# A change to a kernel

A Trainium2 kernel in raw Bass. Each change is traced through the code before it is run; then its result is given, and at the end why.

## The inputs

The reference program's inputs, by name, type and shape:

~~~text
x: float32 [4, 512, 128]
ctx_1024: float32 [4, 154, 128]
mask_SxS2_bk1: bool [512, 154]
mask_BxS2_bf0: bool [4, 154]
L0_attn_W_q: float32 [128, 128]
L0_attn_b_q: float32 [128]
L0_attn_W_k: float32 [128, 128]
L0_attn_b_k: float32 [128]
L0_attn_W_v: float32 [128, 128]
L0_attn_b_v: float32 [128]
L0_attn_W_o: float32 [128, 128]
L0_attn_b_o: float32 [128]
L0_xattn_Wq: float32 [128, 128]
L0_xattn_bq: float32 [128]
L0_xattn_Wk: float32 [128, 128]
L0_xattn_bk: float32 [128]
L0_xattn_Wv: float32 [128, 128]
L0_xattn_bv: float32 [128]
L0_xattn_Wo: float32 [128, 128]
L0_xattn_bo: float32 [128]
L0_ffn_Wg: float32 [8, 128]
L0_ffn_W1: float32 [8, 128, 512]
L0_ffn_b1: float32 [8, 512]
L0_ffn_W2: float32 [8, 512, 128]
L0_ffn_b2: float32 [8, 128]
L1_attn_Wq: float32 [128, 128]
L1_attn_bq: float32 [128]
L1_attn_Wk: float32 [128, 128]
L1_attn_bk: float32 [128]
L1_attn_Wv: float32 [128, 128]
L1_attn_bv: float32 [128]
L1_attn_Wo: float32 [128, 128]
L1_attn_bo: float32 [128]
L1_attn_rel_k: float32 [257, 8]
L1_attn_rel_v: float32 [257, 8]
L1_xattn_Wq: float32 [128, 128]
L1_xattn_bq: float32 [128]
L1_xattn_Wk: float32 [128, 128]
L1_xattn_bk: float32 [128]
L1_xattn_Wv: float32 [128, 128]
L1_xattn_bv: float32 [128]
L1_xattn_Wo: float32 [128, 128]
L1_xattn_bo: float32 [128]
L1_ffn_g1: float32 [128]
L1_ffn_g2: float32 [128]
L1_ffn_wq: float32 [128, 1024]
L1_ffn_wk: float32 [128, 256]
L1_ffn_wv: float32 [128, 256]
L1_ffn_wo: float32 [1024, 128]
L1_ffn_router_w: float32 [128, 8]
L1_ffn_router_b: float32 [8]
L1_ffn_w1: float32 [8, 128, 256]
L1_ffn_w2: float32 [8, 128, 256]
L1_ffn_w3: float32 [8, 256, 128]
~~~

## The kernel

This version passes the check below. Parts that the changes do not touch are left out, as marked.

~~~python
from contextlib import ExitStack
import concourse.bass as bass
from concourse import mybir
ALU = mybir.AluOpType
ACT = mybir.ActivationFunctionType
AX = mybir.AxisListType
F32 = mybir.dt.float32
BF16 = mybir.dt.bfloat16
P = 128
B = 4
S = 512
NT = S // P
# ... lines 13 to 19 left out
GR = P // NG4
# ... lines 21 to 35 left out
HQ, HKV, KD = 16, 4, 64
NG = HQ // HKV
NU = S // DK
# ... lines 39 to 46 left out
COLB = ["A_bq", "B_bq", "B_bk", "D_bq", "D_bk", "E_bq", "E_bk"]
# ... lines 48 to 54 left out
        self.parts = []
# ... lines 56 to 69 left out
def decoder(nc, t, out, last="G"):
# ... lines 71 to 73 left out
    with ctx:
# ... lines 75 to 78 left out
        ps = ctx.enter_context(nc.psum_tensor("ps", [P, 8, 512], F32))
# ... lines 80 to 87 left out
        cpick = sb("cpick", [P, 2, P], BF16)
        cmask = sb("cmask", [P, 2, P], BF16)
# ... lines 90 to 125 left out
        xn = sb("xn", [P, NT, P])
# ... lines 127 to 136 left out
        q_t = sb("q_t", [P, S])
        tmp = sb("tmp", [P, S])
# ... lines 139 to 152 left out
        def cut(n):
            used[0] += n
            assert used[0] <= ARENA, used[0]
            return arena[:, used[0] - n:used[0]]
# ... lines 157 to 164 left out
        SH = [{n: sem(f"s_{n}{i}") for n in ("x", "ctx", "xn", "var", "root", "tr", "xT", "ch", "wo")} for i in range(2)]
        NLN = (3, NX3)
        NNORM = (3, [0, 1, 2, 3][NX3])
        NWO = (2, 1 + (NX3 > 0))
        DH = dict(A=(0, 0), B=(0, 1), C=(0, 2), E=(1, 0), F=(1, 1), G=(1, 2))
        s_aq, s_akv, s_aqr, s_akvr, s_akvp, s_abd, s_aout, s_aao, s_aT, s_aTc = map(sem, (
# ... lines 171 to 173 left out
        XA["B"] = XA["E"] = {n: sem(f"s_x_{n}") for n in (
                "kv", "kt", "vrep", "kbd", "vs", "qp", "qt", "mask", "sc", "top", "mt", "mT", "mTc", "st", "exp", "acc", "sum", "pv", "o")}
# ... lines 176 to 179 left out
        TX = dict(kt=cut(KP), kbd=cut(HG * KP), vs=cut(NPER * P), vrep=cut(NPER * P), bmask=cut(NT * KP // 2),
                  top=cut(NT * H), kcol=cut(NPER), gate=cut(NT), open=cut(NT), r=cut(S), kt4=cut(S), v4=cut(S))
        X_KEEP = used[0]
        TX.update(**{f"pt{z}{g}": cut(S) for z in range(2) for g in range(NG4)})
        X_END = used[0]
        xin = cut(NT * P).rearrange("p (i n) -> p i n", i=NT)
# ... lines 186 to 192 left out
        TA = dict(qf=cut(S), kf=cut(S), v1=cut(NT * AW), bd=cut(AW), den=cut(NT * H), ao=cut(S))
        amask_in, kmask_in = (cut(NT * KS).bitcast(mybir.dt.int32).rearrange("p (t k) -> p t k", k=KS) for _ in range(2))
        causal_in = cut(4 * P).rearrange("p (a n) -> p a n", n=P)
        assert used[0] <= X_END
        used[0] = X_END + NT * P
        TX.update(**{f"acc{g}": cut(S) for g in range(NG4)})
        assert used[0] <= ARENA - E1 * P
        used[0] = X_END + NT * P
        xmask_in = cut(2 * KP).rearrange("p (t k) -> p t k", k=KP)
        selw = cut(NPER * P // 2).bitcast(BF16).rearrange("p (j c) -> p j c", c=P)
        assert used[0] <= ARENA - E1 * P
        def turn(k, b, per=NLN):
            if k == "D":
                return 0, B * per[0] + b
            ph, g = DH[k]
            return ph, b * per[ph] + g
        FILL = dict(A=(8, 0), B=(14, 0), C=(14, 0), D=(14, 0), E=(14, 6), F=(24, 0), G=(14, 0))
        def pe_transpose(pe, b, k, src=xn):
            ph, at = turn(k, b)
            s = SH[ph]
            for _ in range(0 if k == "G" and b + 1 < B else FILL[k][0]):
                nc.tensor.matmul(ps[:, FILL[k][1], :].rearrange("p (a n) -> p a n", a=NT), identb[:, :],
                                 identb[:, :].unsqueeze(1).to_broadcast([P, NT, P]), start=True, stop=True)
            for i in range(NT):
                pe.wait_ge(s["xn"], at * NT + i + 1)
                ins = nc.tensor.transpose(ps[:, 0, i * P:(i + 1) * P], src[:, i, :], c["ident"])
            ins.then_inc(s["tr"], 1)
            pe.wait_ge(s["xT"], at + 1)
        def act_transpose(act, b, k):
            ph, at = turn(k, b)
            act.wait_ge(SH[ph]["tr"], at + 1)
            nc.scalar.copy(xnT[:, :], ps[:, 0, :]).then_inc(SH[ph]["xT"], 1)
        def dve_norm(dve, ch, b, k, keep=None, src=x, dst=xn):
            ph, at = turn(k, b, NNORM)
            s = SH[ph]
            landed = []
            for i in range(NT):
                if ch.parts and i % 2 == 0:
                    ch.wait(ch.parts[i // 2])
                landed.append(ch.mark(nc.vector.bn_stats(stats[:, i, :], src[:, i, :])))
            ch.parts = []
# ... lines 234 to 240 left out
            if k == "F":
# ... lines 242 to 244 left out
            dve.wait_ge(s["root"], at + 1)
            ch(nc.vector.reciprocal(rstd[:, 0:n], root[:, 0:n]))
            for i in range(NT):
                ins = nc.vector.tensor_scalar(dst[:, i, :], src[:, i, :], mv[:, i, 0:1], rstd[:, i:i + 1],
                                        ALU.subtract, ALU.mult)
                if keep is None:
                    ins.then_inc(s["xn"], 1)
            if keep is not None:
                keep(ins)
        def act_root(act, b, k, then=None):
            ph, at = turn(k, b, NNORM)
# ... lines 256 to 258 left out
            act.wait_ge(SH[ph]["var"], at + 1)
# ... lines 260 to 263 left out
        def pe_project(pe, b, ph, g, wo):
            for i in range(NT):
                nc.tensor.matmul(ps[:, OB[ph, g], i * P:(i + 1) * P], aoT[:, i * P:(i + 1) * P], wo,
                                 start=False, stop=True, skip_group_check=True).then_inc(SH[ph]["wo"], 1)
        def pe_bias(ph, g, bo):
            nc.tensor.matmul(ps[:, OB[ph, g], :].rearrange("p (i n) -> p i n", i=NT), c["ones"][0:1, :],
                             row[bo][0:1, :].unsqueeze(1).to_broadcast([1, NT, P]), start=True, stop=False,
                             skip_group_check=True)
        def dve_residual(dve, ch, b, ph, g, src=x, dst=x):
            dve.wait_ge(SH[ph]["wo"], b * NWO[ph] * NT + (g + 1) * NT)
# ... lines 274 to 305 left out
                ins = nc.tensor.transpose(ps[:, 1, i * P:(i + 1) * P], TA["ao"][:, i * P:(i + 1) * P], c["ident"])
# ... lines 307 to 309 left out
        def act_A(act, b):
# ... lines 311 to 314 left out
            nc.scalar.activation(q_t[:, :], ps[:, 1, :], ACT.Relu, bias=colb[:, 0:1]).then_inc(s_aqr, 1)
            act.wait_ge(s_aT, b + 1)
            nc.scalar.copy(aoT[:, :], ps[:, 1, :]).then_inc(s_aTc, 1)
        def dve_A(dve, ch, b):
# ... lines 319 to 337 left out
            nc.vector.tensor_tensor(TA["qf"], q_t[:, :], dec_row[:, :], ALU.mult).then_inc(s_abd, 1)
# ... lines 339 to 348 left out
                nc.vector.tensor_tensor(TA["ao"][:, i * P:(i + 1) * P].rearrange("p (h e) -> p h e", h=H),
                                        o[:, i, 0:P].rearrange("p (h e) -> p h e", h=H),
                                        den[:, i, :].unsqueeze(2).to_broadcast([P, H, DK]), ALU.mult).then_inc(s_aao, 1)
# ... lines 352 to 374 left out
        def pe_X(pe, b, k):
# ... lines 376 to 383 left out
            def scores(n):
# ... lines 385 to 388 left out
                for g in range(NG4):
                    rows = slice(GR * g, GR * (g + 1))
                    ins = nc.tensor.matmul(ps[:, bank + g, 0:2 * KP], q_t[rows, i * P:(i + 1) * P],
                                           kbd_h[rows, 2 * hp:2 * hp + 2, :, :], start=True, stop=k0 == KS,
                                           skip_group_check=True, tile_position=(GR * g, 0))
# ... lines 394 to 398 left out
                ins.then_inc(s["sc"], 1)
            def keys(j):
                for g in range(NG4):
                    n = NG4 * j + g
                    if n >= NXP:
                        pe.wait_ge(s["exp"], both(k, b) * NPER * NG4 + n - NXP + 1)
                    rows = slice(GR * g, GR * (g + 1))
                    nc.tensor.matmul(ps[:, n % NXP, :], kbd[rows, j * P:(j + 1) * P], q_t[rows, :], start=True, stop=False,
                                     skip_group_check=True, tile_position=(GR * g, 0))
            def shift(j):
                for g in range(NG4):
                    rows = slice(GR * g, GR * (g + 1))
                    nc.tensor.matmul(ps[:, (NG4 * j + g) % NXP, :], sel[rows, j, :], mT[rows, :], start=False, stop=False,
                                     skip_group_check=True, tile_position=(GR * g, 0))
            def hide(j):
                for g in range(NG4):
# ... lines 415 to 417 left out
                    else:
                        ins = nc.tensor.matmul(o[:, 0:KP], identb[:, :], xmaskT[:, j, :], start=False, stop=True,
                                               skip_group_check=True)
                    ins.then_inc(s["st"], 1)
            def values(j):
                for g in range(NG4):
                    if j < NPER - 1:
                        pe.wait_ge(s["exp"], both(k, b) * NPER * NG4 + NG4 * j + g + 1)
                    cols = slice(GR * g, GR * (g + 1))
                    ins = nc.tensor.matmul(ps[cols, XV, :], vs[:, j, cols], TX[f"pt{j % 2}{g}"],
                                           start=(j == 0), stop=(j == NPER - 1), skip_group_check=True,
                                           tile_position=(0, GR * g))
                ins.then_inc(s["pv"], 1)
            def sums():
                for j in (0, NPER - 1):
                    for g in range(NG4):
                        if j == 0:
                            pe.wait_ge(s["acc"], both(k, b) * NACC + NACC - NG4 + g + 1)
                        else:
                            pe.wait_ge(s["exp"], both(k, b) * NPER * NG4 + NG4 * j + g + 1)
                        ins = nc.tensor.matmul(ps[GR * g:GR * (g + 1), XS, :], vmask[:, j, :],
                                         TX[f"pt{j % 2}{g}"] if j else TX[f"acc{g}"], start=(j == 0), stop=(j == NPER - 1),
                                         skip_group_check=True, tile_position=(0, GR * g))
                ins.then_inc(s["sum"], 1)
# ... lines 442 to 467 left out
            for i in range(NT):
                pe.wait_ge(s["o"], both(k, b) * NT + i + 1)
                nc.tensor.matmul(ps[:, OB[DH[k][0], 1], i * P:(i + 1) * P], aoT[:, i * P:(i + 1) * P], w[k + "_o"],
                                 start=False, stop=True, skip_group_check=True).then_inc(SH[DH[k][0]]["wo"], 1)
# ... lines 472 to 477 left out
        def act_X(act, b, k):
# ... lines 479 to 485 left out
            nc.scalar.activation(q_t[:, :], ps[:, 4, :], ACT.Identity, bias=colb[:, qb:qb + 1]).then_inc(s["qt"], 1)
# ... lines 487 to 490 left out
            nc.scalar.copy(mT[:, :], ps[:, 4, :]).then_inc(s["mTc"], 1)
            if k == "B":
                act.wait_ge(s_flipped, NPER + 5)
            for n in range(NPER * NG4):
                j, g = n // NG4, n % NG4
                if j >= 2:
                    act.wait_ge(s["pv"], both(k, b) * NPER + j - 1)
                    act.wait_ge(s["acc"], both(k, b) * NACC + NG4 * max(j - 3, 0) + g + 1)
                act.wait_ge(s["st"], both(k, b) * NPER * NG4 + n + 1)
                nc.scalar.activation(TX[f"pt{j % 2}{g}"], ps[:, n % NXP, :], ACT.Exp, scale=scale,
                                     bias=kcol[:, b, j:j + 1] if k == "B" else pcol[:, j:j + 1]).then_inc(s["exp"], 1)
# ... lines 502 to 508 left out
        def dve_X(dve, ch, b, k):
# ... lines 510 to 518 left out
            for n in range(NXH):
                i, hp, bank = n // 2, n % 2, 4 * (n % 2)
                dve.wait_ge(s["sc"], both(k, b) * NXH + n + 1)
                nc.vector.tensor_reduce(top_x[:, i, :, 2 * hp:2 * hp + 2],
                                        ps[:, bank:bank + NG4, 0:2 * KP].rearrange("p g (h k) -> p g h k", h=2)[:, :, :, 0:KS],
                                        AX.X, ALU.max).then_inc(s["top"], 1)
# ... lines 525 to 530 left out
            for j in range(1, NPER - 1):
                for g in range(NG4):
                    dve.wait_ge(s["exp"], both(k, b) * NPER * NG4 + NG4 * j + g + 1)
# ... lines 534 to 537 left out
            dve.wait_ge(s["sum"], both(k, b) + 1)
# ... lines 539 to 541 left out
            for i in range(NT):
# ... lines 543 to 545 left out
                if i == 0:
                    dve.wait_ge(s["pv"], both(k, b) * NPER + NPER)
                nc.vector.tensor_tensor(aoT[:, part[i]], ps[:, XV, part[i]], r[:, part[i]], ALU.mult).then_inc(s["o"], 1)
            if k == "B":
                ph = DH[k][0]
                dve.wait_ge(SH[ph]["wo"], b * NWO[ph] * NT + 2 * NT)
# ... lines 552 to 571 left out
        def dve_first(ch, logits, best, oh, done=None, then=None):
# ... lines 573 to 601 left out
        def pe_masks(pe):
            pe.wait_ge(SH[0]["xn"], turn("B", 0)[1] * NT + 1)
# ... lines 604 to 625 left out
        def act_masks(act):
            for j in (0, 2, 4):
                act.wait_ge(s_flip, j + 1)
                nc.scalar.copy(amaskT[:, j, :], ps[:, 2 + j, :]).then_inc(s_flipped, 1)
            act.wait_ge(s_flip, NPER + 1)
            nc.scalar.copy(sel[:, 0:4, :].rearrange("p a n -> p (a n)"), ps[:, 0, :]).then_inc(s_flipped, 1)
# ... lines 632 to 641 left out
        def pool_prepare(pool):
# ... lines 643 to 649 left out
            nc.gpsimd.tensor_copy(cmask[:, :, :], causal_in[:, 2:4, :]).then_inc(s_mask, 1)
        def dve_prepare(dve):
            dve.wait_ge(s_const[1], 16 * len(GROUPS[1]))
            nc.vector.tensor_reduce(pcol[:, :], vmask[:, :, :], AX.X, ALU.max).then_inc(s_prep, 1)
# ... lines 654 to 739 left out
        def act_C(act):
            nc.scalar.activation(warm[:, 18:19], c["ones"][:, 0:1], ACT.Gelu)
            act.wait_ge(SC["table"], 1)
            for s in range(NS):
# ... lines 744 to 747 left out
                for j in range(NC1):
                    nc.scalar.activation(TC[f"h{s % 2}"][:, j * P:(j + 1) * P], ps[:, 2 + s % 2, j * P:(j + 1) * P], ACT.Gelu,
                                         bias=colb[:, bass.ds(e * NC1 + (len(COLB) + j), 1)]).then_inc(SC["hs"], 1)
# ... lines 751 to 772 left out
        def dve_C(dve, ch):
# ... lines 774 to 779 left out
            def copy(s):
                dve.wait_ge(SC["tx"], s + 1)
                if s >= 2:
                    dve.wait_ge(SC["h"], s - 1)
                V.tensor_copy(TC[f"xT{s % 2}"], ps[:, s % 2, 0:P]).then_inc(SC["xt"], 1)
# ... lines 785 to 833 left out
        QD = NU // 2
# ... lines 835 to 848 left out
        nmax = sb("nmax", [P, NU])
        rsum = sb("rsum", [P, 2, NU])
        rinv = sb("rinv", [P, NU])
# ... lines 852 to 876 left out
        def act_D0(act, b):
# ... lines 878 to 886 left out
            nc.scalar.activation(TD0["kt"], ps[:, 2 + 3 * (b % 2), :], ACT.Identity, bias=colb[:, kb:kb + 1]).then_inc(SD["kt"], 1)
# ... lines 888 to 890 left out
        def dve_D0_norm(dve, ch, b):
            dve_C_add(dve, ch, b)
            if b:
                dve.wait_ge(SH[0]["tr"], turn("D", b)[1])
# ... lines 895 to 919 left out
        def sp_D0(sp, b):
            one = lambda a, b: a[b:b + 1].rearrange("o p n -> p (o n)")
            sp.wait_ge(SD["qt"], b * 2 + 2)
            sp.dma_start(one(q_s, b), q_t[:, :]).then_inc(SD["qsp"], 16)
# ... lines 924 to 944 left out
        def sp_D_other(sp, b, g, halves=(0, 1)):
            for z in halves:
                for h in range(4):
                    src = q_s[g:g + 1, (h * B + b) * DK:(h * B + b + 1) * DK, z * S // 2:(z + 1) * S // 2]
                    c0 = (4 * (g ^ z) + h) * QD
                    sp.dma_start((QI if b else QI0)[z * 64:(z + 1) * 64, c0:c0 + QD],
                                 src.rearrange("o d (i u) -> (o i) d u", i=DK)).then_inc(SD["ld"] if b else SDq[g // 2], 16)
        def sp_D_load(sp, b):
            one = lambda a: a[b:b + 1].rearrange("o p n -> p (o n)")
            sp.wait_ge(SD["a"], 5 * b + 1)
            if b >= 2:
                sp.wait_ge(SD["pv"], 4 * NW * (b - 1))
# ... lines 957 to 961 left out
        def sp_D_store(sp, b):
# ... lines 963 to 967 left out
            for c0 in range(2):
                pairs = lambda a, e: a[64:P, :].rearrange("p (g e n) -> p g e n", g=2 * 4, e=2)[:, :, e, :]
                sp.dma_start(pairs(dst, 1 - c0), pairs(Y2N, c0)).then_inc(SD["yst"], 16)
            sp.wait_ge(SD["yst"], 64 * (b + 1))
        def pe_D(pe):
            def scores(Q):
# ... lines 974 to 980 left out
                if Q >= 1:
                    pe.wait_ge(SD["exp"], 4 * Q - 1)
# ... lines 983 to 989 left out
                for par in range(2):
                    for z in range(2):
# ... lines 992 to 995 left out
                        nc.tensor.matmul(ps[:, (4 * Q + j) % 5, k0:k1], AI[b % 2][64 * z:64 * z + 64, par * NW + w, :],
                                         rk[64 * z:64 * z + 64, r0:r0 + k1 - k0], start=False, stop=True,
                                         skip_group_check=True).then_inc(SD["sc"], 1)
            def flip(Q, j):
                k = 4 * Q + j
                pe.wait_ge(SD["exp"], k + 1)
# ... lines 1002 to 1006 left out
            def values(Q):
                b, w = Q // NW, Q % NW
                q0 = 128 * (Q % 2)
                pe.wait_ge(SD["pta"], 2 * Q + 2)
                pe.wait_ge(SD["ptv"], 2 * Q + 2)
                if Q == 0:
                    pe.wait_ge(SD["ldv"], 16)
                    pe.wait_ge(SD["rv"], 2)
                if w == 0 and b >= 1:
                    pe.wait_ge(SD["yn"], 4 * b)
                elif Q % 2 == 0 and Q:
                    pe.wait_ge(SD["oex"], Q)
                for h in range(2):
                    for t in range(NT):
                        for g in range(4):
                            j0, j1 = 2 * h, 2 * h + 1
                            m = PT[:, Q % 2, j0, t * P + GW * (g ^ j0):t * P + GW * (g ^ j0) + 1]
                            step = S + GW * (g ^ j1) - GW * (g ^ j0)
                            nc.tensor.matmul(ps[GW * g:GW * (g + 1), OBK, q0 + 64 * h:q0 + 64 * h + 64],
                                             VT[b % 2][:, t * P + GW * g:t * P + GW * (g + 1)],
                                             bass.AP(m.tensor, m.offset, [list(m.ap[0]), [step, 2], [1, GW]]),
                                             start=(t == 0), stop=(t == NT - 1), skip_group_check=True,
                                             tile_position=(0, GW * g))
                near = [tiles_D(w, z) for z in range(2)]
                n = len(near[0])
                for par in range(2):
                    for t in range(n):
                        for x4 in range(4):
                            z, ih = x4 // 2, x4 % 2
                            j = 2 * par + z
                            u = unit_D(w, j)[0]
                            t0 = z * RVZ + (8 * u + S - P - P * near[z][t] - RV0) * DK + ih * GW
                            ins = nc.tensor.matmul(ps[GW * x4:GW * (x4 + 1), OBK, 256 + q0 + 64 * par:256 + q0 + 64 * par + 64],
                                                   rv[:, t0:t0 + GW],
                                                   PT[:, Q % 2, j, near[z][t] * P:(near[z][t] + 1) * P]
                                                   .rearrange("p (h i) -> p h i", h=H)[:, :, 4 * ih:4 * ih + 4],
                                                   start=(t == 0), stop=(t == n - 1), skip_group_check=True,
                                                   tile_position=(0, GW * x4))
                            if t == n - 1 and par == 1:
                                ins.then_inc(SD["pv"], 1)
# ... lines 1047 to 1058 left out
            def spread_other(b):
                pe.wait_ge(SD["ee"], 2 * b + 2)
                pe.wait_ge(SD["yn"], 4 * b + 1)
                for z in range(2):
                    nc.tensor.matmul(ps[64 * z:64 * z + 64, OBK, :], rmask[:, :], E2R[:, z * S:(z + 1) * S],
                                     start=True, stop=True, skip_group_check=True).then_inc(SD["r"], 1)
# ... lines 1065 to 1083 left out
        def act_D(act):
            def exp(k):
# ... lines 1086 to 1089 left out
                nc.scalar.activation(PB[k % 6], ps[:, k % 5, :], ACT.Exp, bias=nmax[:, u:u + 1],
                                     accum_out=rsum[:, b % 2, u:u + 1]).then_inc(SD["exp"], 1)
            def copy(k):
                Q, j = k // 4, k % 4
                act.wait_ge(SD["t"], k + 1)
                if Q >= 2:
                    act.wait_ge(SD["pv"], 4 * (Q - 1))
                if Q == 0:
                    act.wait_ge(SD["spill"], 48 * B)
                nc.scalar.copy(PT[:, Q % 2, j, :], ps[:, TB[0], :]).then_inc(SD["pta"], 1)
            def shift(b):
                act.wait_ge(SD["yn"], 4 * b + 4)
                nc.scalar.activation(Y2N, Y2N, ACT.Identity, bias=rvcol[:, 0:1]).then_inc(SD["y2"], 1)
# ... lines 1103 to 1118 left out
        def dve_D(dve):
            build_second(dve, 0)
            def top(k):
                dve.wait_ge(SD["sc"], k // 2 * 2 + 2)
                nc.vector.tensor_reduce(nmax[:, k % NU:k % NU + 1], ps[:, k % 5, :], AX.X, ALU.max, negate=True)\
                    .then_inc(SD["max"], 1)
            def copy(k):
                Q, j = k // 4, k % 4
                dve.wait_ge(SD["t"], k + 1)
                if Q >= 2:
                    dve.wait_ge(SD["pv"], 4 * (Q - 1))
                nc.vector.tensor_copy(PT[:, Q % 2, j, :], ps[:, TB[1], :]).then_inc(SD["ptv"], 1)
            def pick(Q):
                dve.wait_ge(SD["pv"], 4 * (Q + 1))
                if Q >= 2:
                    dve.wait_ge(SD["sum"], Q // 2)
# ... lines 1135 to 1141 left out
            def add(Q):
# ... lines 1143 to 1146 left out
                nc.vector.tensor_reduce(yraw.rearrange("p (a n) -> p a n", a=2)[:, :, w2 * 64:w2 * 64 + 64],
                                        picked.rearrange("p (a n h) -> p a n h", a=2, h=4), AX.X, ALU.add)\
                    .then_inc(SD["sum"], 1)
            def invert(b):
                dve.wait_ge(SD["exp"], NU * (b + 1))
                if b >= 1:
                    dve.wait_ge(SD["ee"], 2 * b)
                nc.vector.reciprocal(rinv[:, :], rsum[:, b % 2, :]).then_inc(SD["rin"], 1)
            def own(b):
                dve.wait_ge(SD["r"], 6 * b + 4)
                dve.wait_ge(SD["sum"], NW // 2 * (b + 1))
# ... lines 1158 to 1222 left out
        def pool_D(pool):
            def spread(b):
                pool.wait_ge(SD["ld"], LD * b)
                if b >= 2:
                    pool.wait_ge(SD["sc"], NU * (b - 1))
# ... lines 1228 to 1230 left out
            def expand(b):
# ... lines 1232 to 1234 left out
                nc.gpsimd.tensor_tensor(E1R.rearrange("p (u i) -> p u i", i=DK), rinv[:, :].unsqueeze(2).to_broadcast([P, NU, DK]),
                                        rmask[:, 0:64:DK].unsqueeze(1).to_broadcast([P, NU, DK]), ALU.mult).then_inc(SD["ee"], 1)
                b0 = c["block"][:, 0:1]
                nc.gpsimd.tensor_tensor(E2R.rearrange("p (z u h) -> p z u h", z=2, h=H),
                                        rinv[:, :].rearrange("p (u z) -> p z u", z=2).unsqueeze(3).to_broadcast([P, 2, QD, H]),
# ... lines 1240 to 1249 left out
        def sp_D1(sp, b):
            sp.dma_start(own4[:, b * S:(b + 1) * S], y1_s[b:b + 1].rearrange("o p n -> p (o n)")).then_inc(SD["ao"], 16)
            for g in range(B):
                for h in range(4):
                    src = y2_s[g:g + 1].rearrange("o (z d) (c h n) -> (o d) z c h n", d=DK, c=B, h=4)[:, :, b, h, :]
                    dst = other4[GW * g + DK * h:GW * g + DK * (h + 1), b * S:(b + 1) * S].rearrange("p (z n) -> p z n", n=QD)
                    sp.dma_start(dst, src).then_inc(SD["ao"], 16)
            sp.dma_start(x4[:, b * S:(b + 1) * S], x_s[b:b + 1].rearrange("o p n -> p (o n)")).then_inc(SD["ao"], 16)
            sp.wait_ge(SD["ao"], b * D1 + D1)
        def pe_D1(pe, b):
            pe_X_context(pe, b, "E")
            pe_bias(1, 0, "D_bo")
            pe.wait_ge(SD["at"], b * 2 + 2)
            pe_project(pe, b, 1, 0, w["D_o"])
        def pool_D1(pool, b):
            pool.wait_ge(SD["ao"], b * D1 + D1)
            for z in range(2):
                own = own4[:, bass.ds(b * S, S)].rearrange("p (w r z i) -> p z i r w", w=NW, r=2, z=2)[:, z]
                other = other4[:, bass.ds(b * S, S)].rearrange("p (z i r w) -> p z i r w", z=2, i=DK, r=2)[:, z]
                nc.gpsimd.tensor_tensor(by_unit(aoT, z), own, other, ALU.add).then_inc(SD["at"], 1)
        def dve_D1(dve, ch, b):
            dve_X_values(dve, b, "E")
            dve_residual(dve, ch, b, 1, 0, src=x4[:, bass.ds(b * S, S)].rearrange("p (i n) -> p i n", i=NT))
        SF = {n: sem("s_f_" + n) for n in ("kp", "kr", "vp", "v", "qp", "qm", "qr", "sc", "max", "exp", "nrm", "t",
# ... lines 1274 to 1281 stand in the diff
        NTQ = HQ * KD // P
        HALVES = (slice(0, KD), slice(KD, P))
        FQB = ((0, 1), (2, 3), (5, 6), (4, 7))
# ... lines 1285 to 1294 stand in the diff
            ch(nc.vector.tensor_reduce(mv[:, :, 0], tmp[:, :].rearrange("p (i n) -> p i n", i=NT), AX.X, ALU.add))
            nc.vector.tensor_scalar(var[:, 0:NT], mv[:, :, 0], 1.0 / P, RMS_EPS, ALU.mult, ALU.add).then_inc(s["var"], 1)
            dve.wait_ge(s["root"], b * NNORM[1] + g + 1)
            ch(nc.vector.reciprocal(rstd[:, 0:NT], root[:, 0:NT]))
            for i in range(NT):
                nc.vector.scalar_tensor_tensor(dst[:, i, :], src[:, i, :], rstd[:, i:i + 1], gamma,
                                               ALU.mult, ALU.mult).then_inc(s["xn"], 1)
        def pe_F(pe, b):
            pe_transpose(pe, b, "F", yn)
            for a in range(HKV * KD // P):
                for m in range(2):
                    nc.tensor.matmul(ps[:, FKB[a][m], :], fwk[:, m, a * P:(a + 1) * P], xnT[:, :],
                                     start=True, stop=True).then_inc(SF["kp"], 1)
# ... lines 1308 to 1310 left out
                ins = nc.tensor.matmul(ps[:, 5 + i // 2, i % 2 * 256:i % 2 * 256 + 256], xnT[:, i * P:(i + 1) * P],
                                       fwv[:, :], start=True, stop=True)
            ins.then_inc(SF["vp"], 1)
            def queries(a):
                if a == 1:
                    pe.wait_ge(SF["kr"], b * 2 + 1)
                elif a == 2:
                    pe.wait_ge(SF["v"], b + 1)
                elif a == 3:
                    pe.wait_ge(SF["kr"], b * 2 + 2)
                for m in range(2):
                    if a >= 4:
                        pe.wait_ge(SF["qm"], b * 2 * NTQ + 2 * (a - 4) + m + 1)
# ... lines 1324 to 1392 stand in the diff
            act_transpose(act, b, "F")
# ... lines 1394 to 1431 stand in the diff
            dve_norm(dve, ch, b, "F", ch)
            ch(nc.vector.tensor_tensor(rstd[:, 0:NT], rstd[:, NT:2 * NT], root[:, 0:NT], ALU.mult))
            for i in range(NT):
                nc.vector.scalar_tensor_tensor(yn[:, i, :], xn[:, i, :], rstd[:, i:i + 1], row["F_g1"],
                                               ALU.mult, ALU.mult).then_inc(SH[1]["xn"], 1)
            if b:
                dve_G_slot(dve, ch, b - 1)
            for a in range(HKV * KD // P):
                dve.wait_ge(SF["kp"], b * 4 + 2 * a + 2)
                nc.vector.tensor_tensor(TF["t%d" % a], ps[:, FKB[a][0], :], rot[:, 2, :], ALU.mult)
                ch(nc.vector.tensor_tensor(TF["u%d" % a], ps[:, FKB[a][1], :], rot[:, 3, :], ALU.mult))
                nc.vector.tensor_tensor(TF["kr%d" % a], TF["t%d" % a], TF["u%d" % a], ALU.add).then_inc(SF["kr"], 1)
            def rotate(a):
                if a >= 2:
                    dve.wait_ge(SF["qr"], b * NTQ + a - 1)
                else:
                    dve.wait_ge(SF["kr"], b * 2 + a + 1)
                for m in range(2):
                    dve.wait_ge(SF["qp"], b * 2 * NTQ + 2 * a + m + 1)
# ... lines 1451 to 1468 stand in the diff
            top(0, 1)
            norm(0, 0)
# ... lines 1471 to 1487 stand in the diff
                nc.gpsimd.tensor_tensor(TF["q%d" % a], TF["t%d" % (a % 2)], TF["u%d" % (a % 2)], ALU.add)\
                    .then_inc(SF["qr"], 1)
        SG = {n: sem("s_g_" + n) for n in ("gate", "d", "e2", "oh", "cum", "seen", "pick", "rank", "slot", "count", "table", "a", "p", "zero", "idx", "pad")}
        SG_out = [sem("s_g_out%d" % i) for i in range(4)]
        ld_c, st_c = ([len(range(z, NS, n)) for z in range(n)] for n in (NXB, 4))
        NC2 = HID2 // P
        used[0] = 0
        GW4 = 2 * P + 2
        G4 = cw[:, 0:NTT * GW4].rearrange("p (t n) -> p t n", n=GW4)
        XBG = [cut(GW4) for _ in range(NXB)]
        g_p = sb("g_p", [P, 1])
        pad8 = sb("g_pad", [P, E2], mybir.dt.int32)
# ... lines 1500 to 1502 left out
        TG = dict(**{f"xT{z}": cut(P) for z in range(2)}, **{f"w{z}": cut(2 * HID2) for z in range(3)},
                  **{n + str(z): cut(HID2) for n in "aph" for z in range(2)}, **{f"y{z}": cut(P) for z in range(4)})
        TG.update(oh=sb("g_oh", [P, NT * 2 * E2])[:, :], cum=sb("g_cum", [P, NT * 2 * E2])[:, :], sum=sb("g_sum", [P, 2 * E2])[:, :])
        yn4, xo4 = (lambda b, k=k: G4[:, b * NT:(b + 1) * NT, k * P:(k + 1) * P] for k in range(2))
        cy4 = lambda b: G4[:, b * NT:(b + 1) * NT, 2 * P]
        gw12 = late[:, sum(LATE[:4]):sum(LATE[:6])].rearrange("p (m e n) -> p m e n", m=2, e=E2)
        CE = 2 * E2
        def pe_G_gate(pe, b):
            pe_transpose(pe, b, "G", yn4(b))
# ... lines 1512 to 1515 left out
        def act_G_gate(act, b):
            act_root(act, b, "G")
            if b + 1 < B:
                act_X_keys(act, b + 1, "E")
            act_transpose(act, b, "G")
        def act_G_second(act, b):
            act.wait_ge(SG["d"], b + 1)
            nc.scalar.activation(gs["e2"][:, :], gs["t1"][:, :], ACT.Exp).then_inc(SG["e2"], 1)
        def dve_G_gate(dve, ch, b):
            V = nc.vector
            dve_rms(dve, ch, b, 2, xn[:, :, :], yn4(b), row["F_g2"])
            ch(V.tensor_tensor(xo4(b), x[:, :, :], xn[:, :, :], ALU.add))
# ... lines 1528 to 1538 left out
        def pe_G_count(pe, b):
# ... lines 1540 to 1544 left out
            nc.tensor.matmul(cum.rearrange("p (i n) -> p i n", i=NT), c["ones"],
                             ohsum[:, :].unsqueeze(1).to_broadcast([P, NT, CE]), start=False, stop=False,
                             skip_group_check=True)
# ... lines 1548 to 1567 left out
            V.tensor_reduce(TG["sum"], TG["oh"].rearrange("p (i n) -> p n i", i=NT), AX.X, ALU.add)
            ch(V.tensor_tensor(junk, cum[:, :, 0, :], cum[:, :, 1, :], ALU.add))
            V.tensor_tensor(ohsum[:, :], ohsum[:, :], TG["sum"], ALU.add)
# ... lines 1571 to 1660 left out
        def act_G(act):
            nc.scalar.activation(warm[:, 19:20], c["ones"][:, 0:1], ACT.Gelu)
            def linear(s):
# ... lines 1664 to 1666 left out
                nc.scalar.copy(TG[f"a{s % 2}"], ps[:, 3 + 2 * (s % 2), 0:HID2]).then_inc(SG["a"], 1)
# ... lines 1668 to 1686 left out
        def dve_G(dve, ch):
# ... lines 1688 to 1691 left out
            def copy(s):
                dve.wait_ge(SC["tx"], NS + s + 1)
                if s >= 2:
                    dve.wait_ge(SC["h"], NS + s - 1)
                V.tensor_copy(TG[f"xT{s % 2}"], ps[:, s % 2, 0:P]).then_inc(SC["xt"], 1)
# ... lines 1697 to 1771 left out
        def _(sp):
# ... lines 1773 to 1777 left out
            def load_group(names, landed):
                for name in names:
# ... lines 1780 to 1792 left out
                    sp.dma_start(dst[tuple(slice(None) for _ in dst.shape)], src).then_inc(landed, 16)
# ... lines 1794 to 1803 left out
            for b in range(B - 1):
                sp.wait_ge(SH[0]["xn"], (b * NLN[0] + DH["B"][1]) * NT + 1)
# ... lines 1806 to 1822 left out
            for b in range(B - 1):
                sp.wait_ge(XA["E"]["kv"], (B + b) * 2 + 2)
# ... lines 1825 to 1877 left out
        def _(dve):
# ... lines 1879 to 1907 left out
            nc.vector.tensor_reduce(rvcol[:, 0:1], rvd, AX.X, ALU.add).then_inc(s_prep, 1)
# ... lines 1909 to 1964 left out
def arrays_of(inputs):
# ... lines 1966 to 1992 left out
    vec.update(F_g1=g["L1_ffn_g1"], F_g2=g["L1_ffn_g2"], G_rb=rb, rank=(E1 - r).astype(f), index=r.astype(f))
# ... lines 1994 to 1998 left out
    for j in range(NPER):
        at = j * P + r
# ... lines 2001 to 2060 left out
~~~

## The check

Each version is built for the chip and then run in the instruction-level simulator with its race detector on. The run must end, and the outputs must be finite and agree with the reference within bounds. A version can fail by a data race, a semaphore race, a deadlock, NaN or inf, wrong values, a read of memory that it has not written, or a refusal by the build. The simulator fills memory that was never written with NaN and refuses most reads of bytes that still belong to an earlier tile.

## Change 1, to the kernel above

~~~diff
--- before.py
+++ after.py
@@ -1274,8 +1274,8 @@
                                            "ptc", "pv", "ao", "wo")}
         used[0] = 0
         TF = dict(t0=cut(S), t1=cut(S), u0=cut(S), u1=cut(S), v=cut(NT * HKV * KD), kr0=cut(S), kr1=cut(S),
-                  nmax=cut(4), rsum=cut(4), rinv=cut(4), p0=cut(2 * S), p1=cut(2 * S),
-                  **{f"q{i}": cut(S) for i in range(HQ * KD // P)}, ao0=q_t[:, :], ao1=tmp[:, :])
+                  nmax=cut(8), rsum=cut(8), rinv=cut(8), p0=cut(2 * S), p1=cut(2 * S),
+                  **{f"q{i}": cut(S) for i in range(HQ * KD // P)})
         assert used[0] <= ARENA - S
         PTF = [[TF[n + str(h)] for h in range(2)] for n in "tu"]
         yn = arena[:, ARENA - S:ARENA].rearrange("p (i n) -> p i n", i=NT)
@@ -1285,10 +1285,21 @@
         FKB = ((2, 3), (4, 7))
         FSB = ((0, 1), (2, 3))
         FTB = (5, 6)
-        IORDER = (3, 0, 2, 1)
-        NUF = NTQ * NT
-        def unit(n):
-            return n // NT, IORDER[n % NT]
+        FOB = (4, 7)
+        FWB = 0
+        PAIR = (((0, 3),), ((0, 0), (0, 2)), ((0, 1), (1, 1)), ((1, 0), (1, 2)), ((1, 3),))
+        NPR = len(PAIR)
+        NGF = NTQ // 2 * NPR
+        def parts(n):
+            at, out = 0, []
+            for z, i in PAIR[n % NPR]:
+                out.append((n // NPR * 2 + z, i, at, at + (i + 1) * P))
+                at += (i + 1) * P
+            return out
+        def tops(b, n):
+            return 2 * (b * NTQ * NT + n // NPR * 2 * NT + sum(map(len, PAIR[:n % NPR])))
+        def groups_of(a):
+            return a // 2 * NPR + (3 if a % 2 == 0 else 5)
         def dve_rms(dve, ch, b, g, src, dst, gamma):
             s = SH[1]
             ch(nc.vector.tensor_tensor(tmp[:, :].rearrange("p (i n) -> p i n", i=NT), src, src, ALU.mult))
@@ -1324,69 +1335,70 @@
                     nc.tensor.matmul(ps[:, FQB[a % 4][m], :], fwq[:, m, a * P:(a + 1) * P], xnT[:, :],
                                      start=True, stop=True).then_inc(SF["qp"], 1)
             def scores(n):
-                a, i = unit(n)
-                wd = (i + 1) * P
                 if n < 2:
                     pe.wait_ge(SF["qm"], b * 2 * NTQ + 2 * (4 + n) + 2)
-                if n % NT == 0:
+                for a, i, c0, c1 in parts(n):
                     pe.wait_ge(SF["qr"], b * NTQ + a + 1)
-                for h in range(2):
-                    nc.tensor.matmul(ps[:, FSB[n % 2][h], 0:wd], TF["q%d" % a][HALVES[h], i * P:(i + 1) * P],
-                                     TF["kr%d" % (a % 2)][HALVES[h], 0:wd], start=True, stop=False, skip_group_check=True)
-                for z in range(2):
                     for h in range(2):
-                        ins = nc.tensor.matmul(ps[:, FSB[n % 2][h], i * P + z * KD:wd], cpick[HALVES[h], z, :],
-                                               cmask[HALVES[h], z, z * KD:P], start=False, stop=(z == 1), skip_group_check=True)
-                        if z == 1:
-                            ins.then_inc(SF["sc"], 1)
+                        nc.tensor.matmul(ps[:, FSB[n % 2][h], c0:c1], TF["q%d" % a][HALVES[h], i * P:(i + 1) * P],
+                                         TF["kr%d" % (a % 2)][HALVES[h], 0:c1 - c0], start=(c0 == 0), stop=False, skip_group_check=True)
+                for a, i, c0, c1 in parts(n):
+                    for z in range(2):
+                        for h in range(2):
+                            ins = nc.tensor.matmul(ps[:, FSB[n % 2][h], c1 - P + z * KD:c1], cpick[HALVES[h], z, :],
+                                                   cmask[HALVES[h], z, z * KD:P], start=False, stop=(z == 1), skip_group_check=True)
+                            if z == 1 and c1 == S:
+                                ins.then_inc(SF["sc"], 1)
             def flip(n):
-                i = unit(n)[1]
                 if n == 0:
                     pe.wait_ge(SF["qm"], b * 2 * NTQ + 2 * 6 + 2)
                 for h in range(2):
-                    pe.wait_ge(SF["nrm"], b * 2 * NUF + 2 * n + h + 1)
+                    pe.wait_ge(SF["nrm"], b * 2 * NGF + 2 * n + h + 1)
                     if n >= 1:
-                        pe.wait_ge(SF["ptc"], b * 2 * NUF + 2 * (n - 1) + h + 1)
-                    for j in range(i + 1):
+                        pe.wait_ge(SF["ptc"], b * 2 * NGF + 2 * (n - 1) + h + 1)
+                    for j in range(NT):
                         ins = nc.tensor.transpose(ps[:, FTB[h], j * P:(j + 1) * P],
                                                   TF["p%d" % (n % 2)][:, h * S + j * P:h * S + (j + 1) * P], c["ident"])
                     ins.then_inc(SF["t"], 1)
             def values(n):
-                a, i = unit(n)
-                pe.wait_ge(SF["ptc"], b * 2 * NUF + 2 * n + 2)
+                pe.wait_ge(SF["ptc"], b * 2 * NGF + 2 * n + 2)
                 if n == 0:
                     pe.wait_ge(SF["qm"], b * 2 * NTQ + 2 * NTQ)
-                elif n % NT == 0:
-                    pe.wait_ge(SF["ao"], b * NTQ + a)
-                for j in range(i + 1):
-                    for h in range(2):
-                        v0 = j * HKV * KD + (2 * a + h) % HKV * KD
-                        ins = nc.tensor.matmul(ps[HALVES[h], 4, i * P:(i + 1) * P], TF["v"][:, v0:v0 + KD],
-                                               PTF[n % 2][h][:, j * P:(j + 1) * P], start=(j == 0), stop=(j == i),
-                                               skip_group_check=True)
-                        if j == i:
-                            ins.then_inc(SF["pv"], 1)
+                for a, i, c0, c1 in parts(n):
+                    if a >= 2:
+                        pe.wait_ge(SF["ao"], b * NTQ + a - 1)
+                    for j in range(i + 1):
+                        for h in range(2):
+                            v0 = j * HKV * KD + (2 * a + h) % HKV * KD
+                            ins = nc.tensor.matmul(ps[HALVES[h], FOB[a % 2], i * P:(i + 1) * P], TF["v"][:, v0:v0 + KD],
+                                                   PTF[n % 2][h][:, c0 + j * P:c0 + (j + 1) * P], start=(j == 0), stop=(j == i),
+                                                   skip_group_check=True)
+                            if j == i and c1 == S:
+                                ins.then_inc(SF["pv"], 1)
             def project(a):
                 pe.wait_ge(SF["ao"], b * NTQ + a + 1)
                 for i in range(NT):
-                    ins = nc.tensor.matmul(ps[:, 7, i * P:(i + 1) * P], TF["ao%d" % (a % 2)][:, i * P:(i + 1) * P],
+                    ins = nc.tensor.matmul(ps[:, FWB, i * P:(i + 1) * P], TF["q%d" % a][:, i * P:(i + 1) * P],
                                            fwo[:, a, :], start=(a == 0 and i == 0), stop=(a == NTQ - 1),
                                            skip_group_check=True)
-                ins.then_inc(SF["wo"], 1)
+                if a == NTQ - 1:
+                    ins.then_inc(SF["wo"], 1)
             for a in range(NTQ):
                 queries(a)
             for n in range(2):
                 scores(n)
-            for n in range(NUF):
-                a, r = n // NT, n % NT
+            for n in range(NGF):
                 flip(n)
-                if n + 2 < NUF:
+                if n + 2 < NGF:
                     scores(n + 2)
                 if n >= 1:
                     values(n - 1)
-                if r == 2 and a >= 1:
-                    project(a - 1)
-            values(NUF - 1)
+                if n == NGF - 2:
+                    for a in range(NTQ // 2):
+                        project(a)
+            for a in range(NTQ // 2, NTQ - 1):
+                project(a)
+            values(NGF - 1)
             project(NTQ - 1)
         def act_F(act, b):
             act_root(act, b, "F", then=ACT.Exp)
@@ -1394,38 +1406,36 @@
             act.wait_ge(SF["vp"], b + 1)
             nc.scalar.copy(TF["v"], ps[:, 5:7, :].rearrange("p a n -> p (a n)")).then_inc(SF["v"], 1)
             def exp(n, h):
-                wd = (unit(n)[1] + 1) * P
-                k4 = n % 2 * 2 + h
-                act.wait_ge(SF["max"], b * 2 * NUF + 2 * n + h + 1)
                 if n >= 2:
-                    act.wait_ge(SF["t"], b * 2 * NUF + 2 * (n - 2) + h + 1)
-                nc.scalar.activation(TF["p%d" % (n % 2)][:, h * S:h * S + wd], ps[:, FSB[n % 2][h], 0:wd], ACT.Exp,
-                                     bias=TF["nmax"][:, k4:k4 + 1],
-                                     accum_out=TF["rsum"][:, k4:k4 + 1]).then_inc(SF["exp"], 1)
+                    act.wait_ge(SF["t"], b * 2 * NGF + 2 * (n - 2) + h + 1)
+                for k, (a, i, c0, c1) in enumerate(parts(n)):
+                    k8 = n % 2 * 4 + h * 2 + k
+                    act.wait_ge(SF["max"], tops(b, n) + h * len(parts(n)) + k + 1)
+                    ins = nc.scalar.activation(TF["p%d" % (n % 2)][:, h * S + c0:h * S + c1], ps[:, FSB[n % 2][h], c0:c1], ACT.Exp,
+                                               bias=TF["nmax"][:, k8:k8 + 1], accum_out=TF["rsum"][:, k8:k8 + 1])
+                ins.then_inc(SF["exp"], 1)
             def copy(n, h):
-                wd = (unit(n)[1] + 1) * P
-                act.wait_ge(SF["t"], b * 2 * NUF + 2 * n + h + 1)
+                act.wait_ge(SF["t"], b * 2 * NGF + 2 * n + h + 1)
                 if n == 0 and h == 0:
                     act.wait_ge(SF["qr"], b * NTQ + NTQ)
                 if n >= 2:
-                    act.wait_ge(SF["pv"], b * 2 * NUF + 2 * (n - 1))
-                nc.scalar.copy(PTF[n % 2][h][:, 0:wd], ps[:, FTB[h], 0:wd]).then_inc(SF["ptc"], 1)
+                    act.wait_ge(SF["pv"], b * 2 * NGF + 2 * (n - 1))
+                nc.scalar.copy(PTF[n % 2][h], ps[:, FTB[h], :]).then_inc(SF["ptc"], 1)
             def gather(a):
-                act.wait_ge(SF["pv"], b * 2 * NUF + (a + 1) * 2 * NT)
-                if a >= 2:
-                    act.wait_ge(SF["wo"], b * NTQ + a - 1)
-                nc.scalar.copy(TF["ao%d" % (a % 2)], ps[:, 4, :]).then_inc(SF["ao"], 1)
+                act.wait_ge(SF["pv"], b * 2 * NGF + 2 * groups_of(a))
+                nc.scalar.copy(TF["q%d" % a], ps[:, FOB[a % 2], :]).then_inc(SF["ao"], 1)
             exp(0, 0)
             exp(0, 1)
             exp(1, 0)
-            for n in range(NUF):
-                if n + 1 < NUF:
+            for n in range(NGF):
+                if n + 1 < NGF:
                     exp(n + 1, 1)
                 copy(n, 0)
                 copy(n, 1)
-                if n % NT == 0 and n:
-                    gather(n // NT - 1)
-                if n + 2 < NUF:
+                for a in range(NTQ - 1):
+                    if n == groups_of(a):
+                        gather(a)
+                if n + 2 < NGF:
                     exp(n + 2, 0)
             gather(NTQ - 1)
         def dve_F(dve, ch, b):
@@ -1451,18 +1461,20 @@
                     nc.vector.tensor_tensor(TF["tu"[m] + str(a % 2)], ps[:, FQB[a % 4][m], :], rot[:, m, :], ALU.mult)\
                         .then_inc(SF["qm"], 1)
             def top(n, h):
-                wd = (unit(n)[1] + 1) * P
-                k4 = n % 2 * 2 + h
-                dve.wait_ge(SF["sc"], b * 2 * NUF + 2 * n + h + 1)
-                nc.vector.tensor_reduce(TF["nmax"][:, k4:k4 + 1], ps[:, FSB[n % 2][h], 0:wd], AX.X, ALU.max, negate=True)\
-                    .then_inc(SF["max"], 1)
+                dve.wait_ge(SF["sc"], b * 2 * NGF + 2 * n + h + 1)
+                for k, (a, i, c0, c1) in enumerate(parts(n)):
+                    k8 = n % 2 * 4 + h * 2 + k
+                    nc.vector.tensor_reduce(TF["nmax"][:, k8:k8 + 1], ps[:, FSB[n % 2][h], c0:c1], AX.X, ALU.max, negate=True)\
+                        .then_inc(SF["max"], 1)
             def norm(n, h):
-                wd = (unit(n)[1] + 1) * P
-                k4 = slice(n % 2 * 2 + h, n % 2 * 2 + h + 1)
-                dve.wait_ge(SF["exp"], b * 2 * NUF + 2 * n + h + 1)
-                ch(nc.vector.reciprocal(TF["rinv"][:, k4], TF["rsum"][:, k4]))
-                nc.vector.tensor_scalar(TF["p%d" % (n % 2)][:, h * S:h * S + wd], TF["p%d" % (n % 2)][:, h * S:h * S + wd],
-                                        TF["rinv"][:, k4], None, ALU.mult).then_inc(SF["nrm"], 1)
+                k8 = n % 2 * 4 + h * 2
+                both8 = slice(k8, k8 + len(parts(n)))
+                p = TF["p%d" % (n % 2)][:, h * S:(h + 1) * S]
+                dve.wait_ge(SF["exp"], b * 2 * NGF + 2 * n + h + 1)
+                ch(nc.vector.reciprocal(TF["rinv"][:, both8], TF["rsum"][:, both8]))
+                for k, (a, i, c0, c1) in enumerate(parts(n)):
+                    ins = nc.vector.tensor_scalar(p[:, c0:c1], p[:, c0:c1], TF["rinv"][:, k8 + k:k8 + k + 1], None, ALU.mult)
+                ins.then_inc(SF["nrm"], 1)
             for a in range(NTQ):
                 rotate(a)
             top(0, 0)
@@ -1471,17 +1483,17 @@
             top(1, 0)
             norm(0, 1)
             top(1, 1)
-            for n in range(NUF):
-                if n + 1 < NUF:
+            for n in range(NGF):
+                if n + 1 < NGF:
                     norm(n + 1, 0)
-                if n + 2 < NUF:
+                if n + 2 < NGF:
                     top(n + 2, 0)
-                if n + 1 < NUF:
+                if n + 1 < NGF:
                     norm(n + 1, 1)
-                if n + 2 < NUF:
+                if n + 2 < NGF:
                     top(n + 2, 1)
-            dve.wait_ge(SF["wo"], b * NTQ + NTQ)
-            ch(nc.vector.tensor_tensor(xn[:, :, :], ps[:, 7, :].rearrange("p (i n) -> p i n", i=NT), xn[:, :, :], ALU.add))
+            dve.wait_ge(SF["wo"], b + 1)
+            ch(nc.vector.tensor_tensor(xn[:, :, :], ps[:, FWB, :].rearrange("p (i n) -> p i n", i=NT), xn[:, :, :], ALU.add))
         def pool_F(pool, b):
             for a in range(NTQ):
                 pool.wait_ge(SF["qm"], b * 2 * NTQ + 2 * a + 2)
~~~

### Trace

1. Hunks in order.
 - TF: nmax, rsum and rinv grow from 4 to 8 columns. `ao0=q_t`, `ao1=tmp` go.
 - Constants: FOB (4, 7), FWB 0, PAIR, `parts`, `tops`, `groups_of`. NGF replaces NUF.
 - PE: scores packs up to two parts in a bank. flip always transposes 4 blocks. values writes bank 4 or 7. project reads `q%d` and writes bank 0, with one `wo` increment per batch.
 - ACT: exp runs per part, copy is full width, gather writes `q%d`.
 - DVE: top and norm run per part. The last wait is `wo >= b + 1`, then a read of bank 0.

2. Numbers. NTQ = 16*64/128 = 8, NPR = 5, NGF = 20. The widths per group are 512; 128+384; 256+256; 128+384; 512. Every group ends at c1 == S, so `sc` and `pv` rise by 2 per group. An `a` pair has 1+2+2+2+1 = 8 parts, which covers i = 0..3 for both z.

3. Do `tops` counts match? For b=0, n=1: 2*(0+0+1) = 2, and top(0,0), top(0,1) gave 2. Part k of half h waits for 2 + 2h + k + 1, so 3 to 6. For n=5: 2*8 = 16, from 8 parts in two halves. DVE issues top(n,0), then top(n,1), so the index names the right reduction. For b=1 the base is 2*32 = 64 = 4 pairs * 16. Correct.

4. Does the second part of a score bank lose or gain data? `start=(c0 == 0)` clears the whole bank's bits over the written quadrants. The second part uses start=False on columns whose bits are clear, so it overwrites, as the Trainium skill's PSUM page says. The mask matmuls come after both parts and add. Row halves h=0 and h=1 use separate banks. Each `sc` increment sits on the last write for its h.

5. Reuse of score banks: scores(n+2) follows flip(n), which waits for both `nrm` of n. norm(n,h) waits for `exp`, incremented on the last part, and exp waits for its `max`. Banks, nmax (top(n+2) waits for `sc`) and rsum (exp(n+2) waits for `t` of n) are all ordered. A one-part group uses only its first column of rsum, through `both8`, so nothing unwritten is read. The scalar `[P,1]` rinv is ready through `ch`.

6. values: group 0 waits for qm 16, so rotate(7) has left banks 4 and 7. a=2 starts in group 5 and waits for ao 1, from gather(0) at n=3. a=3 starts in group 7 and waits for ao 2, from gather(1) at n=5. Within a bank each (a, i) group finishes before the next start=True, and the h halves occupy different quadrants. The clear removes bits only. PT columns c0+j*P match the packed transposes.

7. Could gather stall? gather(0) at n=3 waits for pv 6, that is values(2), issued in PE iteration 3 after flip(3). flip(3) needs nrm(3) and ptc(2), both before gather(0). gather(6) at n=18 waits for pv 36, values(17), in iteration 18. project(0..3) at n=18 needs ao 4; gather(3) is at n=10. project(4..6) needs ao 7, from gather(6). values(19), gather(7), project(7) close the end. No cycle.

8. `q%d` as output: gather(a) overwrites q_a. All scores of a precede its last `pv` on PE, and matmuls complete in order, so the reads are over. Pool rewrites q_a in the next batch only after qm, which follows that batch's qp matmuls, which follow project on PE. Closed.

9. Space: TF grows by 12 columns. Its sum is 2048+1024+1024+24+2048+4096 = 10264. ARENA is left out, so the assert cannot be totalled; the growth is 48 bytes per partition.

10. project in bank 0 during n=18: scores(18) used banks 0 and 1, flip(18) has waited for nrm of 18, and scores(19) is in banks 2 and 3. start=True at a=0, i=0 clears bits; the others overwrite, then accumulate. Free at that moment.

11. Who touches bank 0 after project(7)? DVE waits for `wo >= b + 1` and then reads `ps[:, FWB, :]`, bank 0. Formerly it read bank 7. PE does not wait for that read inside pe_F. The next printed PE function for this batch is pe_G_gate, whose first statement is `pe_transpose(pe, b, "G", yn4(b))`. For b = 0, 1, 2 the filler count is 0, and its transposes into bank 0 wait for `xn`. That comes from dve_rms, after the DVE read in program order, and dve_rms reads xn behind `ch`. Those are ordered.

12. For b = 3, `0 if k == "G" and b + 1 < B else FILL[k][0]` gives FILL["G"] = (14, 0). Fourteen matmuls write `ps[:, 0, :]`, 512 columns of identb, before any `pe.wait_ge` in the function. They follow project(7) on PE, while DVE is only released by project(7)'s increment. Could a line order the read first? The `xn` wait stands after the filler loop, and `wo` goes PE to DVE only. In the old code the filler hit bank 0 while the sum sat in bank 7, so it was harmless. Now a PE write and a DVE read share bank 0 in all quadrants with nothing printed between them. The PSUM page of the Trainium skill calls such an overlap a collision; the data is also overwritten by identity rows.

13. The PE program's order around pe_F(3) and pe_G_gate(3) is left out, as are the banks of the E keys for b < 3. A hidden wait on DVE could close the gap, but pe_transpose prints none.

14. Forecast: packing, counts, gathers and waits hold. The moved projection bank meets the unguarded filler of the last batch. The race detector should report PE writing bank 0 against DVE's final read in F, before wrong values are compared.

Verdict before the run: it fails with a data race (chance of passing: 13 in 100).

### Result

The version failed with a data race.

~~~text
PsumBankConflict: PSUM bank conflict (core 0): Activation READ(ps) and the earlier DVE READ(ps) both use PSUM bank 2, partitions 0-31, and nothing orders them: the earlier instruction is DVE instruction #1252 and engine Activation is only synchronized with DVE instructions through #1251.
Prior Instruction I-23973 : DVE TensorReduce out=[dt.float32@arena_set+4101:[[12000, 128], [1, 1]]] in=[dt.float32@ps_set+1152:[[4096, 128], [1, 384]]] op=AluOpType.max axis=AxisListType.X negate=True  update:S[s_f_max]++1
Current Instruction I-19066 : ACT Activation wait:S[s_f_max]>=3 out=[dt.float32@arena_set+5144:[[12000, 128], [1, 128]], dt.float32@arena_set+4108:[[12000, 128], [1, 1]]] in=[dt.float32@ps_set+1024:[[4096, 128], [1, 128]], dt.float32@arena_set+4100:[[12000, 128], [1, 1]], 1, 0] func=ActivationFunctionType.Exp 
~~~

## Trying a fix

The message names ACT's `exp(1, 0)`, part 0, reading `ps` bank 2 (offset 1024, 128 columns) after `s_f_max >= 3`, against DVE's reduction of part 1 in the same bank (offset 1152, 384 columns). `tops(0, 1)` is 2, so `tops(b, n) + h * len(parts(n)) + k + 1` counts only the first reduction; the second, raising the count to 4, may still read. Packing two parts per bank set this off. The wait must count every `top` of (n, h): `(h + 1) * len(parts(n))`.

Step 12 also stands: PE's later bank 0 writes can meet DVE's final sum read. A second `wo` increment on that read, awaited by PE, covers the filler and any left-out PE work; moving only the filler would cover less.

~~~diff
--- before.py
+++ after.py
@@ -1401,4 +1401,5 @@
             values(NGF - 1)
             project(NTQ - 1)
+            pe.wait_ge(SF["wo"], 2 * b + 2)
         def act_F(act, b):
             act_root(act, b, "F", then=ACT.Exp)
@@ -1411,5 +1412,5 @@
                 for k, (a, i, c0, c1) in enumerate(parts(n)):
                     k8 = n % 2 * 4 + h * 2 + k
-                    act.wait_ge(SF["max"], tops(b, n) + h * len(parts(n)) + k + 1)
+                    act.wait_ge(SF["max"], tops(b, n) + (h + 1) * len(parts(n)))
                     ins = nc.scalar.activation(TF["p%d" % (n % 2)][:, h * S + c0:h * S + c1], ps[:, FSB[n % 2][h], c0:c1], ACT.Exp,
                                                bias=TF["nmax"][:, k8:k8 + 1], accum_out=TF["rsum"][:, k8:k8 + 1])
@@ -1493,6 +1494,8 @@
                 if n + 2 < NGF:
                     top(n + 2, 1)
-            dve.wait_ge(SF["wo"], b + 1)
-            ch(nc.vector.tensor_tensor(xn[:, :, :], ps[:, FWB, :].rearrange("p (i n) -> p i n", i=NT), xn[:, :, :], ALU.add))
+            dve.wait_ge(SF["wo"], 2 * b + 1)
+            nc.vector.tensor_tensor(xn[:, :, :], ps[:, FWB, :].rearrange("p (i n) -> p i n", i=NT), xn[:, :, :], ALU.add)\
+                .then_inc(SF["wo"], 1)
+            dve.wait_ge(SF["wo"], 2 * b + 2)
         def pool_F(pool, b):
             for a in range(NTQ):
~~~

All DVE maxima of a bank now finish before ACT reads it. `wo` becomes 2b+1 from PE, then 2b+2 from DVE; DVE needs only the first to run, so no cycle forms, and its own wait replaces `ch` for `xn`. PE cannot raise the next count early, because it waits for 2b+2. The remaining risk is a left-out user of the arena or of `wo`, or another shared bank hidden behind the first message. Chance of passing: 76 in 100.

The patched version passed the check.

The run confirms the `max` wait, which cures the reported fault; the patched version was not run on a chip. The `wo` handshake was never tested alone, and its reach over left-out PE work is a guess. It orders more than the filler case needs: in every batch PE's work after `pe_F` now waits for DVE's last add. Filler in bank 7, whose reader `gather(7)` PE has awaited by then, was another choice for the last batch; it was not tried, and it would not cover left-out PE work.

## Why change 1 failed

The deciding rule is on the PSUM page of the Trainium skill: two engines may not be in one bank and quadrant together, even when both read and their columns are disjoint. Before the change each bank had one reduction, and `exp` waited for it, so the wait for the value also cleared the bank. On a chip the page reports `PSUM_COLLISION`, with colliding readers mostly returning wrong data.

The trace in hindsight. The outcome was reached by a wrong cause: bank 0, PE against DVE, instead of bank 2, ACT against DVE. Step 12 decided it. Step 3's arithmetic is right, but it tested only which value was ready. Step 5 is right that `scores(n + 2)` comes after every use of the banks by group n, but its "all ordered" is false for ACT against DVE within a group: the first `max` wait covers one part and not the bank. Step 14 repeats this with "counts, gathers and waits hold" and expects bank 0 to be reported. The `G` filler doubt is not settled by the message. The patched version makes PE wait for the bank 0 read, so the overlap cannot occur there; whether it raced without that wait was not run, and steps 11 to 13 rest on left-out program order.

To carry over. When two engines use one PSUM bank in the same 32-partition quadrants, check that each access by one is ordered before or after each access by the other, whatever the columns and even if both only read. A wait for the value that an instruction needs may not cover the other engine's later accesses to that bank.
